# Conditioned normalisation, causal attention, GRU and feed-forward with residuals

A Trainium2 kernel in raw Bass, and a series of changes to it. Each change is traced through the code, then its result is given.

The attention phase runs over `NG` = 8 groups of `GT` = 4 tiles, each tile holding 4 batch rows of 32 steps on 128 partitions. The tensor engine writes scores, transposed probabilities, outputs and projections to PSUM. The vector, scalar and pool engines share the softmax, and `normalise` divides by the row sums. `transpose_attn`, `attn_out` and `project_out` pass each tile through `ps_m`, and a `residual` adds the projection to `xf` in SBUF and counts `x1_out`. When `x1_out` reaches 64, a 32-step GRU and the feed-forward output read `xf`. Each engine has its own instruction stream, and semaphore counts order the streams against one another.

## The inputs

The reference program's inputs, by name, type and shape:

~~~text
x: float32 [128, 32, 256]
cond_2048: float32 [128, 256]
L0_cond_rms_weight: float32 [256]
L0_cond_Wk: float32 [256, 256]
L0_cond_Wo: float32 [256, 256]
L0_cond_ln_gamma: float32 [256]
L0_cond_ln_beta: float32 [256]
L0_attn_W_attn: float32 [256, 768]
L0_attn_b_attn: float32 [768]
L0_attn_W_proj: float32 [256, 256]
L0_attn_b_proj: float32 [256]
L0_cond2_W_ih: float32 [256, 768]
L0_cond2_W_hh: float32 [256, 768]
L0_cond2_b_ih: float32 [768]
L0_cond2_b_hh: float32 [768]
L0_ffn_weight: float32 [256, 256]
L0_ffn_scale_weight: float32 [256]
L0_ffn_bias: float32 [256]
~~~

## The kernel

This version passes the check below. Parts that the changes do not touch are left out, as marked.

~~~python
from contextlib import ExitStack
import numpy as np
import concourse.bass as bass
from concourse import mybir
ALU = mybir.AluOpType
ACT = mybir.ActivationFunctionType
AX_X = mybir.AxisListType.X
F32 = mybir.dt.float32
I32 = mybir.dt.int32
F32R = mybir.dt.float32r
B, S, E = 128, 32, 256
NH, HD = 32, 8
NBLK = 8
P = 128
C = E // P
TB = P // S
GT = 4
GB = GT * TB
NG = B // GB
NT = B // TB
HG = 4
RH = 2
KH = P // RH // 8
NQ = NH // HG
HW = NQ // 2
GC = GT * P
GH = 2
TH = GT // GH
HT = TH * S
VW = NQ * HD
MASKED = -10000.0
EPS = 1e-6
SCALE = float(np.float32(1.0) / np.sqrt(np.float32(HD)))
QUADS = S // 4
CHAINS = ((0,), (1,), (2, 3, 4), (5, 6, 7))
CW = max(len(c) for c in CHAINS)
EARLY = 6
BY_POOL = range(NT - GT, NT - 1)
DMA = 16
LO_ROW = 32
MH = LO_ROW + GB
FILL_OFFSET = {("r", 0): 0, ("z", 0): 0, ("r", 1): 1, ("z", 1): 1, ("n", 0): 2, ("n", 1): 3}
V_GAMMA, V_BETA, V_BPROJ, V_FFNB, V_BIH, V_BHH, V_BQ, V_BK, V_BV = 0, 2, 4, 6, 8, 14, 20, 22, 24
NVEC = 26
R_Q, R_RMS, R_FSC = range(3)
NROW = 3
def shape_constants():
    q, k = np.arange(S)[:, None], np.arange(S)[None, :]
    causal = k <= q
    slope = 2.0 ** (-(8.0 / NH))
    fill = np.tile(np.where(causal, 0.0, MASKED - (k - q) * slope), (TB, 1))
    keep = np.tile(causal.astype(np.float32), (TB, 1))
    key = np.tile(np.exp((np.arange(S) - (S - 1)) * slope), P // S)[:, None]
# ... lines 54 to 62 left out
K_ID, K_FILL, K_KEEP, K_KEY, K_MEMBER = 0, P, P + S, P + 2 * S, P + 2 * S + 1
K_SHARE = K_MEMBER + MH
K_HEAD_KEY = K_SHARE + GC
NCONST = K_HEAD_KEY + HG
def adaln_attn_gru_ffn(nc, x_tok, x_feat, cond_t, wkwo, wqkv, wp, wih, whh, wf, vecs, rows, consts, v_dram, out):
    ctx = ExitStack()
    with ctx:
        def sb(name, shape, dt=F32):
            return ctx.enter_context(nc.sbuf_tensor(name, shape, dt))
        def sem(name):
            return ctx.enter_context(nc.semaphore(name))
# ... lines 74 to 87 left out
        cT = sb("cT", [CW, P])
        cmx = sb("cmx", [CW, GB])
        csum = sb("csum", [CW, GB])
        wcol = sb("wcol", [P, NG])
        ra = sb("ra", [P, MH])
        share_r = sb("share_r", [P, GC], F32R)
        proj_r = sb("proj_r", [P, E], F32R)
        st = sb("st", [P, GT, 6])
        mv = sb("mv", [P, GT, 2])
        rstd = sb("rstd", [P, GT])
        centre = sb("centre", [P, GT])
        minus_half = sb("minus_half", [P, GT])
        xo = sb("xo", [P, C, P])
        minus_one = sb("minus_one", [P, GT])
        carrier = sb("carrier", [P, 3])
        table_probe = sb("table_probe", [P, 1])
        eps_t = sb("eps_t", [P, GT])
        wqr = sb("wqr", [P, E])
        w_kwo = sb("w_kwo", [P, C, 2 * E])
        w_p, w_f = (sb(n, [P, C, E]) for n in ("w_p", "w_f"))
        w_ih = sb("w_ih", [P, C, 3 * E])
        w_hh = sb("w_hh", [P, C, 3 * E])
        vec = sb("vec", [P, NVEC])
        brz = sb("brz", [P, 4])
        row = sb("row", [P, NROW, E])
# ... lines 113 to 118 left out
        with ExitStack() as first_group_only:
            w_qkv = first_group_only.enter_context(nc.sbuf_tensor("w_qkv", [P, C, 3 * E], F32))
            kw_ahead = first_group_only.enter_context(nc.sbuf_tensor("kw_ahead", [P, NG + 1, E], F32))
            blkT_odd = first_group_only.enter_context(nc.sbuf_tensor("blkT_odd", [P, C, GB, NBLK], F32))
        w_ih_r = [sb(f"w_ih_r{k}", [P, C, 3 * E], F32R) for k in range(2)]
        w_f_r = [sb(f"w_f_r{k}", [P, C, E], F32R) for k in range(2)]
        with ExitStack() as attention_only:
            kbd = attention_only.enter_context(nc.sbuf_tensor("kbd", [P, C, KH, GC], F32))
            vbd = attention_only.enter_context(nc.sbuf_tensor("vbd", [P, HG + 1, GH, TB, TH * VW], F32))
            qn = attention_only.enter_context(nc.sbuf_tensor("qn", [P, 2, C, GC], F32))
            kn = attention_only.enter_context(nc.sbuf_tensor("kn", [P, C, GC], F32))
            vn = attention_only.enter_context(nc.sbuf_tensor("vn", [P, GH, HG, TH * VW], F32))
            sc = attention_only.enter_context(nc.sbuf_tensor("sc", [P, 2, NH * S], F32))
            pT = attention_only.enter_context(nc.sbuf_tensor("pT", [P, NQ, P], F32))
            xg = attention_only.enter_context(nc.sbuf_tensor("xg", [P, GT, E], F32))
            y = attention_only.enter_context(nc.sbuf_tensor("y", [P, GT, E], F32))
            masked = attention_only.enter_context(nc.sbuf_tensor("masked", [P, NH * S], F32))
# ... lines 136 to 144 left out
        Q_COLS, K_COLS, V_COLS = (slice(m * E, (m + 1) * E) for m in range(3))
# ... lines 146 to 151 left out
        ps_s = ctx.enter_context(nc.psum_tensor("ps_s", [P, 1024], F32))
        ps_t = ctx.enter_context(nc.psum_tensor("ps_t", [P, 1024], F32))
        ps_o = ctx.enter_context(nc.psum_tensor("ps_o", [P, 512], F32))
        ps_m = ctx.enter_context(nc.psum_tensor("ps_m", [P, 512], F32))
        ps_a = ctx.enter_context(nc.psum_tensor("ps_a", [P, 1024], F32))
# ... lines 157 to 220 left out
        sc_max = sem("sc_max")
        sc_sub = [sem("sc_sub_dve"), sem("sc_sub_pool")]
        sc_exp = sem("sc_exp")
        pt_mm = sem("pt_mm")
        pt_out = sem("pt_out")
        pv_mm = sem("pv_mm")
        den_inv = sem("den_inv")
        o_norm = sem("o_norm")
        ot_mm = sem("ot_mm")
        ot_out = sem("ot_out")
        x1_mm = sem("x1_mm")
        x1_out = sem("x1_out")
        xo_out = sem("xo_out")
        w_ready = sem("w_ready")
        g_r = sem("g_r")
        g_z = sem("g_z")
        g_n = sem("g_n")
        n_filled = sem("n_filled")
        s_r = sem("s_r")
        s_z = sem("s_z")
        zc_done = sem("zc_done")
        zh_done = sem("zh_done")
        rh_done = sem("rh_done")
        npre_done = sem("npre_done")
        n_done = sem("n_done")
# ... lines 246 to 262 left out
        def blkT(k):
            return (blkT_even, blkT_odd)[k % 2]
        def product_bank(k):
            return {0: ps_a[:, 0:512], 1: ps_m[:, :], 2: ps_t[:, 0:512], 3: ps_t[:, 512:1024],
                    4: ps_s[:, 512:1024], 5: ps_m[:, :]}.get(k, ps_a[:, 0:512])
        def block_keys(k):
            return kw_ahead[:, k % 2, :] if k else kw_first[:, 0, :]
        def block_outs(k):
            return kw_ahead[:, k + 1, :] if k else kw_first[:, 1, :]
        def keys_and_outs(k):
            return kw_ahead[:, k % 2:k + 2:k + 1 - k % 2, :] if k else kw_first[:, :, :]
        def x_group(g):
            return x_tok[bass.ds(g * GT, GT), :, :].rearrange("t p e -> p t e")
        def gate_bank(which, m):
            return {"r": ps_s, "z": ps_t, "n": ps_a}[which][:, m * 512:(m + 1) * 512]
        def slot_of(which, m, t):
            return (t - FILL_OFFSET[which, m]) % 4
        def gate_part(which, m, t):
            slot = slot_of(which, m, t)
            return gate_bank(which, m)[:, slot * B:(slot + 1) * B]
        def x_pair(x, c, u):
            return x[:, c, 2 * u * B:(2 * u + 2) * B]
        def step_pair(c, u):
            return xf[:, c, :, 2 * u:2 * u + 2, :].rearrange("p g t b -> p t g b")
        def halves(p):
            def view(a, h):
                return a[:, h * 512:(h + 1) * 512].rearrange("p (h k) -> p h k", k=S)
            return [(h, view(masked, h), view(sc[:, p, :], h), mx[:, p, h * NH // 2:(h + 1) * NH // 2])
                    for h in range(2)]
        @block.sync
        def _(sp):
            def load_x(k):
                sp.dma_start(xf[:, :, k, :, :].rearrange("p c t b -> p c (t b)"), x_feat[k]).then_inc(l_xf[k], DMA)
            load_x(0)
            sp.dma_start(w_kwo[:, :, :], wkwo).then_inc(l_kwo, DMA)
# ... lines 298 to 311 left out
            def load_k(k, half):
                cols = slice(half * TH * P, (half + 1) * TH * P)
                for h in range(KH):
                    sp.dma_start(kbd[h:P:KH, :, h, cols], kn[h:P:KH, :, cols]).then_inc(k_in[half], DMA)
            def save_v(k, half):
                sp.dma_start(v_dram[bass.ds(k, 1), half, :, :, :].rearrange("o h p n -> p (o h) n"),
                             vn[:, half, :, :]).then_inc(v_saved, DMA)
            def load_v(k, half):
                for h in range(HG):
                    sp.dma_start(vbd[32 * h:32 * h + 32, h, half, :, :],
                                 v_dram[bass.ds(k, 1), half, h, :, :].rearrange("o (b s) n -> s (o b) n", b=TB)
                                 ).then_inc(v_in[half], DMA)
# ... lines 324 to 357 left out
            def store(f, m):
                sp.wait_ge(f_out, 4 * C * f + 4 * m + 4)
                sp.dma_start(out[f, :, m, :], ost[:, f % 2, m, :]).then_inc(stored[f % 2][m], DMA)
            def store_last(half):
                f = QUADS - 1
                cols = slice(2 * half * B, (2 * half + 2) * B)
                sp.wait_ge(f_out, 4 * C * f + 4 * half + 4)
                sp.dma_start(out[f, :, :, cols], ost[:, f % 2, :, cols]).then_inc(stored[f % 2][half], DMA)
# ... lines 366 to 374 left out
        def _(pool):
            nc.gpsimd.memset(oT[:, :, :], 0.0).then_inc(warm_zeros, 1)
            nc.gpsimd.memset(minus_half[:, :], -0.5).then_inc(pool_consts, 1)
            nc.gpsimd.memset(minus_one[:, :], -1.0).then_inc(pool_consts, 1)
            nc.gpsimd.memset(eps_t[:, :], EPS).then_inc(pool_consts, 1)
            nc.gpsimd.memset(proj_r[:, :].bitcast(F32), 0.0).then_inc(proj_zero, 1)
            nc.gpsimd.memset(kbd[:, :, :, :], 0.0).then_inc(zeroed, 1)
            pool.wait_ge(pool_consts, 3)
            def inverse_std(k):
                pool.wait_ge(bn_done, 2 * k + 4)
                pool.wait_ge(y_done, GT * k)
                nc.gpsimd.tensor_tensor(rstd[:, :], mv[:, :, 1], eps_t[:, :], ALU.add).then_inc(eps_added, 1)
                nc.gpsimd.tensor_tensor(centre[:, :], mv[:, :, 0], minus_one[:, :], ALU.mult).then_inc(mean_neg, 1)
                pool.wait_ge(eps_added, k + 2)
                nc.gpsimd.tensor_tensor(rstd[:, :], rstd[:, :], minus_half[:, :], ALU.pow).then_inc(std_done, 1)
                pool.wait_ge(mean_neg, k)
                pool.wait_ge(std_done, k + 2)
                nc.gpsimd.tensor_tensor(centre[:, :], centre[:, :], rstd[:, :], ALU.mult).then_inc(centre_done, 1)
            def inverse_std_half(h):
                tiles = slice(h * TH, (h + 1) * TH)
                pool.wait_ge(eps_added, h + 1)
                nc.gpsimd.tensor_tensor(rstd[:, tiles], rstd[:, tiles], minus_half[:, tiles],
                                        ALU.pow).then_inc(std_done, 1)
            def inverse_rms(j):
                cols = slice(CHAINS[j][0], CHAINS[j][-1] + 1)
                pool.wait_ge(c_mean, j + 1)
                nc.gpsimd.tensor_tensor(rinv[:, cols], rinv[:, cols], minus_half[:, 0:len(CHAINS[j])],
                                        ALU.pow).then_inc(c_pow, 1)
            def block_sums(k):
                pool.wait_ge(l_xf[k], DMA)
                if k > 1:
                    pool.wait_ge(kw_mm, k - 1)
                for c in range(C):
                    if k > 1:
                        pool.wait_ge(blk_sum, C * (k - 1) + c + 1)
                    four = xf[:, c, k, :, :].rearrange("p (n a w) b -> p n a w b", a=2, w=2)
                    nc.gpsimd.tensor_tensor(blk_pair[:, c, :, :, :], four[:, :, :, 0, :], four[:, :, :, 1, :],
                                            ALU.add).then_inc(blk_half, 1)
                for c in range(C):
                    pool.wait_ge(blk_half, C * (k - 1) + c + 1)
                    nc.gpsimd.tensor_tensor(blkT(k)[:, c, :, :].rearrange("p b n -> p n b"), blk_pair[:, c, :, 0, :],
                                            blk_pair[:, c, :, 1, :], ALU.add).then_inc(blk_sum, 1)
            def fill_ones():
                ones = vbd[:, HG, :, :, :].rearrange("p f b (n d) -> p (f b n) d", d=HD)
                pool.wait_ge(vbd_zero, 1)
                pool.wait_ge(l_small, 3 * DMA)
                nc.gpsimd.tensor_copy(ones[:, :, 0:HG], head_key.unsqueeze(1).to_broadcast([P, GT * TB * NQ, HG])
                                      ).then_inc(zeroed, 1)
# ... lines 423 to 427 left out
            inverse_std_half(1)
            inverse_rms(1)
            block_sums(4)
            block_sums(5)
            fill_ones()
            inverse_rms(2)
            inverse_std(1)
            def softmax_shift(n):
                _, kept, shifted, m = halves(n % 2)[1]
                pool.wait_ge(sc_max, 2 * n + 2)
                nc.gpsimd.tensor_tensor(shifted, kept, m.unsqueeze(2).to_broadcast([P, NH // 2, S]),
                                        ALU.subtract).then_inc(sc_sub[1], 1)
            def residual(n, g, i):
                for c in range(C):
                    pool.wait_ge(xo_out, C * (n - BY_POOL[0]) + c + 1)
                    xs = xf[:, c, bass.ds(g, 1), :, i * TB:(i + 1) * TB].rearrange("p o t b -> p (o b) t")
                    nc.gpsimd.tensor_tensor(xs, xo[:, c, :].rearrange("p (b t) -> p b t", b=TB), xs,
                                            ALU.add).then_inc(x1_out, 1)
            def rest_of_gru_weights(i):
                w, w_r = (w_ih[:, i, :], [r[:, i, :] for r in w_ih_r]) if i < C else (
                    w_f[:, :, :], [r[:, :, :] for r in w_f_r])
                pool.wait_ge(w_hi, i + 1)
                nc.gpsimd.tensor_tensor(w_r[1], w, w_r[0], ALU.subtract).then_inc(w_lo, 1)
            softmax_shift(0)
            for g in range(NG):
                for i in range(GT):
                    n = GT * g + i
                    if i == 0 and g == 2:
                        inverse_rms(3)
                    if n + 1 < NT:
                        softmax_shift(n + 1)
                    if n - 1 in BY_POOL:
                        residual(n - 1, (n - 1) // GT, (n - 1) % GT)
                    if i == 1 and g + EARLY < NG:
                        block_sums(g + EARLY)
                    if i == 2 and g + 2 < NG:
                        inverse_std(g + 2)
                    if g == NG - 2 and i > 0:
                        rest_of_gru_weights(i - 1)
        @block.scalar
        def _(act):
            def copy_out(dst, src):
                return nc.scalar.activation(dst, src, ACT.Copy)
            def cond_out(k):
                act.wait_ge(kw_mm, k + 1)
                if k > 2:
                    act.wait_ge(kw_red, 2 * k - 2)
                copy_out(keys_and_outs(k), product_bank(k).rearrange("p (a e) -> p a e", a=2)).then_inc(kw_out, 1)
# ... lines 476 to 482 left out
            def cond_exp(j):
                rows_j = slice(0, len(CHAINS[j]))
                act.wait_ge(c_sub, j + 1)
                nc.scalar.activation(cT[rows_j, :], cT[rows_j, :], ACT.Exp).then_inc(c_exp, 1)
            def normalise_tokens(k, tiles=range(GT)):
                act.wait_ge(std_done, k + 2 if k else tiles[0] // TH + 1)
                act.wait_ge(centre_done, k + 2 if k else tiles[0] // TH + 1)
                for i in tiles:
                    nc.scalar.activation(y[:, i, :], y[:, i, :], ACT.Identity, bias=centre[:, i:i + 1],
                                         scale=rstd[:, i:i + 1]).then_inc(y_done, 1)
            def round_y(k, c):
                act.wait_ge(yt_mm, C * k + c + 1)
                copy_out(yT_r[0][:, c, :], ps_a[:, c * 512:(c + 1) * 512]).then_inc(yt_hi, 1)
            def q_chunk(k, m):
                act.wait_ge(q_mm, C * k + m + 1)
                if m == 0 and k >= 2:
                    act.wait_ge(sc_mm, 2 * GT * (k - 1))
                nc.scalar.activation(qn[:, k % 2, m, :], ps_a[:, m * GC:(m + 1) * GC], ACT.Identity,
                                     bias=bq[:, m:m + 1], scale=SCALE).then_inc(q_out, 1)
            def k_chunk(k, m):
                act.wait_ge(k_mm, C * k + m + 1)
# ... lines 504 to 506 left out
                nc.scalar.activation(kn[:, m, :], ps_a[:, m * GC:(m + 1) * GC], ACT.Identity,
                                     bias=b_qkv[:, C + m:C + m + 1], scale=1.0).then_inc(k_out, 1)
            def v_half(k, half):
                act.wait_ge(v_mm, 2 * k + half + 1)
                if half == 0:
                    act.wait_ge(v_saved, 2 * DMA * k)
                nc.scalar.activation(vn[:, half, :, :].rearrange("p h (t w) -> p t h w", t=TH),
                                     ps_a[:, half * 512:(half + 1) * 512].rearrange("p (t h w) -> p t h w", t=TH, h=HG),
                                     ACT.Identity, scale=key_factor).then_inc(v_out, 1)
            def softmax_exp(n, p):
                for h in range(2):
                    act.wait_ge(sc_sub[h], n + 1)
                    part = sc[:, p, h * 512:(h + 1) * 512]
                    nc.scalar.activation(part, part, ACT.Exp).then_inc(sc_exp, 1)
            def probs_out(n):
                for h in range(2):
                    act.wait_ge(pt_mm, 2 * n + h + 1)
                    act.wait_ge(pv_mm, n)
                    copy_out(pT[:, h * HW:(h + 1) * HW, :].rearrange("p q n -> p (q n)"),
                             ps_t[:, h * 512:(h + 1) * 512]).then_inc(pt_out, 1)
            def projection_out(n):
                act.wait_ge(x1_mm, n + 1)
                if n > BY_POOL[0]:
                    act.wait_ge(x1_out, C * n)
                for c in range(C):
                    nc.scalar.activation(xo[:, c, :], ps_m[:, E + c * P:E + (c + 1) * P], ACT.Identity,
                                         bias=b_out[:, c:c + 1], scale=1.0).then_inc(xo_out, 1)
            def attn_out(n):
                act.wait_ge(ot_mm, n + 1)
                copy_out(oT[:, :, :].rearrange("p c n -> p (c n)"), ps_m[:, 0:E]).then_inc(ot_out, 1)
            def round_weights(cols):
                for c in range(C):
                    nc.scalar.activation(w_qkv_r[0][:, c, cols], w_qkv[:, c, cols], ACT.Identity,
                                         scale=vec[:, V_GAMMA + c:V_GAMMA + c + 1]).then_inc(wqkv_hi, 1)
            act.wait_ge(warm_zeros, 1)
            copy_out(vbd[:, :, :, :, :].rearrange("p f h b n -> p (f h b) n"),
                     oT[:, 0, :].unsqueeze(1).to_broadcast([P, (HG + 1) * GH * TB, TH * VW])).then_inc(vbd_zero, 1)
            cond_out(0)
            act.wait_ge(l_small, 3 * DMA)
# ... lines 546 to 575 left out
            def tile_step(g, i):
# ... lines 577 to 590 left out
                if i == 1 and not last_group:
                    q_chunk(g + 1, 0)
                    q_chunk(g + 1, 1)
                if i == 1 and g + 2 < NG:
                    round_proj(g + 2, proj_ps)
                if i == 2 and not last_group:
                    v_half(g + 1, 0)
                    v_half(g + 1, 1)
                if i == 3 and g + 2 < NG:
                    normalise_tokens(g + 2)
                if i == 3 and g + EARLY < NG:
                    cond_out(g + EARLY)
                if n - 1 in BY_POOL:
                    projection_out(n - 1)
                if n + 1 < NT:
                    softmax_exp(n + 1, (n + 1) % 2)
                if g == NG - 2 and i <= C:
                    if i == 0:
                        act.wait_ge(wqkv_lo, 3 * C)
                        act.wait_ge(proj_mm, NG)
                        act.wait_ge(w_ready, 2)
                    if i < C:
                        copy_out(w_ih_r[0][:, i, :], w_ih[:, i, :]).then_inc(w_hi, 1)
                    else:
                        copy_out(w_f_r[0][:, :, :], w_f[:, :, :]).then_inc(w_hi, 1)
            for g in range(NG):
# ... lines 617 to 620 left out
            def sigmoid(t, gate):
                dst, mm, done, b0 = {"r": (rg, g_r, s_r, 0), "z": (zg, g_z, s_z, 2)}[gate]
                act.wait_ge(mm, t + 1)
                for c in range(C):
                    nc.scalar.activation(dst[:, c, :], gate_part(gate, c, t), ACT.Sigmoid,
                                         bias=brz[:, b0 + c:b0 + c + 1]).then_inc(done, 1)
            def candidate(t):
                for c in range(C):
                    act.wait_ge(npre_done, C * t + c + 1)
                    nc.scalar.activation(ng[:, c, :], npre[:, c, :], ACT.Tanh).then_inc(n_done, 1)
            def round_state(t):
                f, slot = t // 4, t % 4
                if slot == 0 and f >= 2:
                    act.wait_ge(f_mm, 2 * f - 2)
                act.wait_ge(h_done, C * t + C)
                copy_out(h_r[0][:, f % 2, :, slot * B:(slot + 1) * B], hT[:, t % 2, :, :]).then_inc(h_hi, 1)
            def round_input(u):
                for c in range(C):
                    copy_out(x_pair(x_r[0], c, u).rearrange("p (t g b) -> p t g b", t=2, g=NG), step_pair(c, u)
                             ).then_inc(x_hi, 1)
            act.wait_ge(x1_out, C * (B // TB))
            for u in range(2):
                round_input(u)
# ... lines 644 to 654 left out
        def _(dve):
            dve.wait_ge(l_xf[0], DMA)
            for c in range(C):
                nc.vector.tensor_reduce(blkT(0)[:, c, :, :].rearrange("p b n -> p n b"),
                                        xf[:, c, 0, :, :].rearrange("p (n w) b -> p n b w", w=S // NBLK),
                                        axis=AX_X, op=ALU.add).then_inc(blk_sum, 1)
            dve.wait_ge(l_small, 3 * DMA)
            nc.vector.tensor_tensor(wqr[:, :], row[:, R_Q, :], row[:, R_RMS, :], ALU.mult).then_inc(wq_done, 1)
            def cond_sums(k):
                keys, col = block_keys(k), slice(k, k + 1)
                dve.wait_ge(kw_out, k + 1)
                nc.vector.tensor_tensor_reduce(out=junk[:, 0, :], in0=keys, in1=keys, scale=1.0, scalar=0.0,
                                               op0=ALU.mult, op1=ALU.add, accum_out=ssq[:, col]).then_inc(kw_red, 1)
                nc.vector.tensor_tensor_reduce(out=junk[:, 1, :], in0=keys, in1=wqr[:, :], scale=1.0, scalar=0.0,
                                               op0=ALU.mult, op1=ALU.add, accum_out=dotq[:, col]).then_inc(kw_red, 1)
            def cond_mean(j):
                cols = slice(CHAINS[j][0], CHAINS[j][-1] + 1)
                dve.wait_ge(kw_red, 2 * CHAINS[j][-1] + 2)
                nc.vector.tensor_scalar(rinv[:, cols], ssq[:, cols], 1.0 / E, EPS, ALU.mult, ALU.add).then_inc(c_mean, 1)
            def cond_scores(j):
                cols = slice(CHAINS[j][0], CHAINS[j][-1] + 1)
                dve.wait_ge(c_pow, j + 1)
                nc.vector.tensor_tensor(cs[:, cols], dotq[:, cols], rinv[:, cols], ALU.mult).then_inc(c_dot, 1)
            def chain_rows(j):
                w = len(CHAINS[j])
                return (w, ps_o[0:w, 320:320 + P].rearrange("g (b n) -> g b n", n=NBLK),
                        cT[0:w, :].rearrange("g (b n) -> g b n", n=NBLK), cmx[0:w, :], csum[0:w, :])
            def cond_shift(j):
                w, row_ps, cTv, top, _ = chain_rows(j)
                dve.wait_ge(c_row, j + 1)
                nc.vector.tensor_reduce(top, row_ps, axis=AX_X, op=ALU.max).then_inc(c_max, 1)
                dve.wait_ge(c_max, j + 1)
                nc.vector.tensor_tensor(cTv, row_ps, top.unsqueeze(2).to_broadcast([w, GB, NBLK]),
                                        ALU.subtract).then_inc(c_sub, 1)
# ... lines 689 to 697 left out
            def keep_weights(j):
                dve.wait_ge(c_col, j + 1)
                nc.vector.tensor_copy(wcol[:, CHAINS[j][0]:CHAINS[j][-1] + 1],
                                      ps_o[:, 320 + P:320 + P + len(CHAINS[j])]).then_inc(weights_kept, 1)
# ... lines 702 to 709 left out
            def rest_of_proj(k, bank):
                dve.wait_ge(proj_hi, k + 1)
                nc.vector.tensor_tensor(proj_r[LO_ROW:MH, :], bank[LO_ROW:MH, :], proj_r[LO_ROW:MH, :],
                                        ALU.subtract).then_inc(proj_lo, 1)
# ... lines 714 to 721 left out
            def add_proj(k, banks):
                for h in range(2):
                    add_proj_half(k, h, banks)
            def token_stats_half(h):
# ... lines 726 to 736 left out
                dve.wait_ge(bn_done, 2 * h + 2)
                nc.vector.tensor_scalar(rstd[:, part], mv[:, part, 1], EPS, None, ALU.add).then_inc(eps_added, 1)
            def centre_half(h):
                part = slice(h * TH, (h + 1) * TH)
                dve.wait_ge(std_done, h + 1)
                nc.vector.scalar_tensor_tensor(centre[:, part], mv[:, part, 0], -1.0, rstd[:, part],
                                               ALU.mult, ALU.mult).then_inc(centre_done, 1)
            def token_stats(k):
                for i in range(GT):
                    dve.wait_ge(z_done, 2 * k + i // 2 + 1)
                    last = nc.vector.bn_stats(st[:, i, :], y[:, i, :])
                last.then_inc(bn_done, 1)
            def mean_and_variance(k):
                dve.wait_ge(bn_done, 2 * k + 3)
                nc.vector.memset(carrier[:, 2:3], 0.0)
                for i in range(GT):
                    last = nc.vector.bn_aggr(mv[:, i, :], st[:, i, :])
                last.then_inc(bn_done, 1)
# ... lines 755 to 760 left out
            def rest_of_y(k):
                for c in range(C):
                    dve.wait_ge(yt_hi, C * k + c + 1)
                    nc.vector.tensor_tensor(yT_r[1][:, c, :], ps_a[:, c * 512:(c + 1) * 512], yT_r[0][:, c, :],
                                            ALU.subtract).then_inc(yt_lo, 1)
            def all_biases():
                dve.wait_ge(beta_mm, 1)
                nc.vector.tensor_tensor(b_qkv[:, :], shift_ps, vec[:, V_BQ:V_BQ + 3 * C],
                                        ALU.add).then_inc(b_qkv_done, 1)
                dve.wait_ge(b_qkv_done, 1)
                nc.vector.tensor_scalar(bq[:, :], b_qkv[:, 0:C], SCALE, None, ALU.mult).then_inc(w_ready, 1)
# ... lines 772 to 780 left out
            def softmax_max(n, p):
                for h, kept, _, m in halves(p):
                    dve.wait_ge(sc_out, 2 * n + h + 1)
                    nc.vector.tensor_reduce(m, kept, axis=AX_X, op=ALU.max).then_inc(sc_max, 1)
            def softmax_shift(n, p):
                _, kept, shifted, m = halves(p)[0]
                dve.wait_ge(sc_max, 2 * n + 1)
                nc.vector.tensor_tensor(shifted, kept, m.unsqueeze(2).to_broadcast([P, NH // 2, S]),
                                        ALU.subtract).then_inc(sc_sub[0], 1)
            def normalise(n):
                dve.wait_ge(pv_mm, n + 1)
                o5 = ps_o[:, 0:NQ * 40].rearrange("p (q s d) -> p q s d", q=NQ, s=HG + 1)
                nc.vector.reciprocal(rden[:, :].rearrange("p (q s) -> p q s", s=HG),
                                     o5[:, :, HG, 0:HG]).then_inc(den_inv, 1)
                dve.wait_ge(den_inv, n + 1)
                nc.vector.tensor_tensor(
                    on[:, :].rearrange("p (s q d) -> p q s d", q=NQ, s=HG), o5[:, :, 0:HG, :],
                    rden[:, :].rearrange("p (q s) -> p q s", s=HG).unsqueeze(3).to_broadcast([P, NQ, HG, HD]),
                    ALU.mult).then_inc(o_norm, 1)
            def residual(n, g, i):
                dve.wait_ge(x1_mm, n + 1)
                for c in range(C):
                    xs = xf[:, c, bass.ds(g, 1), :, i * TB:(i + 1) * TB].rearrange("p o t b -> p (o b) t")
                    nc.vector.scalar_tensor_tensor(
                        xs, ps_m[:, E + c * P:E + (c + 1) * P].rearrange("p (b t) -> p b t", b=TB),
                        b_out[:, c:c + 1], xs, ALU.add, ALU.add).then_inc(x1_out, 1)
            dve.wait_ge(wq_done, 1)
            cond_sums(0)
            cond_mean(0)
# ... lines 810 to 833 left out
            nc.vector.tensor_tensor(b_out[:, :], bias_ps, vec[:, V_BPROJ:V_BPROJ + C],
                                    ALU.add).then_inc(b_out_done, 1)
            rest_of_weights(3, V_COLS)
            rest_of_proj(1, proj_ps_1)
# ... lines 838 to 847 left out
            def gru_constants():
                dve.wait_ge(l_gru, 4 * DMA)
                nc.vector.tensor_tensor(w_f[:, :, :], w_f[:, :, :], row[:, R_FSC, :].unsqueeze(1).to_broadcast([P, C, E]),
                                        ALU.mult).then_inc(w_ready, 1)
                nc.vector.tensor_tensor(brz[:, :], vec[:, V_BIH:V_BIH + 4], vec[:, V_BHH:V_BHH + 4],
                                        ALU.add).then_inc(w_ready, 1)
            def tile_step(g, i):
                n = GT * g + i
# ... lines 856 to 873 left out
                    keep_weights(2 + g // 2)
                if norm_ahead and i == 1:
                    select_blocks(g + 2)
                if norm_ahead and i == 2:
                    token_stats(g + 2)
                if n + 1 < NT:
                    softmax_max(n + 1, (n + 1) % 2)
                    softmax_shift(n + 1, (n + 1) % 2)
                if i == 0 and g in (0, 2):
                    cond_shift(2 + g // 2)
                if norm_ahead and i == 2:
                    mean_and_variance(g + 2)
                if n > 0 and n - 1 not in BY_POOL:
                    residual(n - 1, (n - 1) // GT, (n - 1) % GT)
                if g == 1 and i == 3:
                    gru_constants()
                if norm_ahead and i == 1:
                    rest_of_proj(g + 2, proj_ps)
            for g in range(NG):
                for i in range(GT):
                    tile_step(g, i)
            normalise(NT - 1)
            residual(NT - 1, NG - 1, GT - 1)
            def state(t):
                old, new = hT[:, (t + 1) % 2, :, :], hT[:, t % 2, :, :]
# ... lines 899 to 901 left out
                for c in range(C):
                    dve.wait_ge(s_r, C * t + c + 1)
                    nc.vector.scalar_tensor_tensor(rg[:, c, :], ps_o[:, c * B:(c + 1) * B],
                                                   vec[:, V_BHH + 4 + c:V_BHH + 5 + c], rg[:, c, :],
                                                   ALU.add, ALU.mult).then_inc(rh_done, 1)
                for c in range(C):
                    dve.wait_ge(rh_done, C * t + c + 1)
                    nc.vector.scalar_tensor_tensor(npre[:, c, :], gate_part("n", c, t),
                                                   vec[:, V_BIH + 4 + c:V_BIH + 5 + c], rg[:, c, :],
                                                   ALU.add, ALU.add).then_inc(npre_done, 1)
                dve.wait_ge(s_z, C * t + C)
                nc.vector.tensor_scalar(zc[:, :, :], zg[:, :, :], -1.0, 1.0, ALU.mult, ALU.add).then_inc(zc_done, 1)
                nc.vector.tensor_tensor(zh[:, :, :], zg[:, :, :], old, ALU.mult).then_inc(zh_done, 1)
                dve.wait_ge(zc_done, t + 1)
# ... lines 916 to 919 left out
                for c in range(C):
                    dve.wait_ge(nz_done, C * t + c + 1)
                    nc.vector.tensor_tensor(new[:, c, :], ng[:, c, :], zh[:, c, :], ALU.add).then_inc(h_done, 1)
            def rest_of_state(t):
                f, part = t // 4, slice(t % 4 * B, (t % 4 + 1) * B)
                dve.wait_ge(h_hi, t + 1)
                nc.vector.tensor_tensor(h_r[1][:, f % 2, :, part], hT[:, t % 2, :, :], h_r[0][:, f % 2, :, part],
                                        ALU.subtract).then_inc(h_lo, 1)
# ... lines 928 to 933 left out
            def emit_step(f, m, e, src):
                nc.vector.scalar_tensor_tensor(
                    ost[:, f % 2, m, e * B:(e + 1) * B].rearrange("p (g b) -> p g b", g=NG),
                    src.rearrange("p (g b) -> p g b", g=NG),
                    vec[:, V_FFNB + m:V_FFNB + m + 1], xf[:, m, :, 4 * f + e, :],
                    ALU.add, ALU.add).then_inc(f_out, 1)
            def emit(f, m):
                if f >= 2:
# ... lines 942 to 945 left out
            def emit_last(half, bank):
# ... lines 947 to 951 left out
                for m in range(C):
                    for e in range(2):
                        emit_step(f, m, 2 * half + e, bank[:, (2 * m + e) * B:(2 * m + e + 1) * B])
            dve.wait_ge(x1_out, C * (B // TB))
            for u in range(3):
                rest_of_input(u)
# ... lines 958 to 970 left out
        def _(pe):
# ... lines 972 to 978 left out
            def block_products(k):
                for c in range(C):
                    block_product(k, c)
            def cond_row(j):
                pe.wait_ge(c_dot, j + 1)
                nc.tensor.matmul(ps_o[0:len(CHAINS[j]), 320:320 + P], cs[:, CHAINS[j][0]:CHAINS[j][-1] + 1], ident,
                                 start=True, stop=True).then_inc(c_row, 1)
            def cond_col(j):
                w = len(CHAINS[j])
                pe.wait_ge(c_wt, j + 1)
                nc.tensor.matmul(ps_o[:, 320 + P:320 + P + w], cT[0:w, :], ident[0:w, 0:w],
                                 start=True, stop=True).then_inc(c_col, 1)
            def batch_proj(k, bank):
                pe.wait_ge(kw_out, k + 1)
                pe.wait_ge(ra_ready, k + 1)
                nc.tensor.matmul(bank, ra[:, :], block_outs(k), start=True, stop=True).then_inc(proj_mm, 1)
# ... lines 995 to 1102 left out
            def probs_v(n, g, i):
                pe.wait_ge(v_in[i // 2], HG * DMA * (g + 1))
                pe.wait_ge(pt_out, 2 * n + 2)
                for q in range(NQ):
                    for b in range(TB):
                        col = i % TH * VW + q * HD
                        last = nc.tensor.matmul(
                            ps_o[32 * b:32 * b + 32, q * 40:(q + 1) * 40], pT[:, q, 32 * b:32 * b + 32],
                            vbd[:, :, i // TH, b, col:col + HD],
                            start=True, stop=True, tile_position=(0, 32 * b))
                last.then_inc(pv_mm, 1)
            def transpose_attn(n):
                pe.wait_ge(o_norm, n + 1)
                if n - 1 in BY_POOL:
                    pe.wait_ge(xo_out, C * (n - BY_POOL[0]))
                for c in range(C):
                    last = nc.tensor.transpose(ps_m[:, c * P:(c + 1) * P], on[:, c * P:(c + 1) * P], ident)
                last.then_inc(ot_mm, 1)
            def project_out(n):
                pe.wait_ge(ot_out, n + 1)
                for m in range(C):
                    for c in range(C):
                        last = nc.tensor.matmul(ps_m[:, E + m * P:E + (m + 1) * P], w_p[:, c, m * P:(m + 1) * P],
                                                oT[:, c, :], start=(c == 0), stop=(c == C - 1))
                last.then_inc(x1_mm, 1)
            def keep_warm(products):
                for _ in range(products):
                    nc.tensor.matmul(warm_ps, oT[:, 0, :], oT[:, :, :].rearrange("p c n -> p (c n)"),
                                     start=True, stop=True)
# ... lines 1132 to 1234 left out
            GATE_COL = {"r": 0, "z": E, "n": 2 * E}
            def last_in_bank(gate, m, t):
                last = t
                while last + 1 < S and slot_of(gate, m, last + 1) != 0:
                    last += 1
                return last
# ... lines 1241 to 1256 left out
            def ffn(f, m):
                pe.wait_ge(h_lo, 4 * f + 4)
                if C * f + m > 0:
                    pe.wait_ge(f_out, 4 * (C * f + m))
                exact_product(ps_m[:, :], w_f_r, m * P, [h[:, f % 2, :, :] for h in h_r]).then_inc(f_mm, 1)
            def ffn_last(half, bank):
                f = QUADS - 1
# ... lines 1264 to 1285 left out
            from_state(0, (None,))
            pe.wait_ge(x1_out, C * (B // TB))
            from_input_exactly("r", 0).then_inc(g_r, 1)
            pe.wait_ge(pt_out, 2 * NT)
            from_state(0, ("z",), first=True)
            pe.wait_ge(w_lo, C + 1)
# ... lines 1292 to 1310 left out
def kernel(x, cond_2048, L0_cond_rms_weight, L0_cond_Wk, L0_cond_Wo, L0_cond_ln_gamma, L0_cond_ln_beta,
# ... lines 1312 to 1316 left out
    x, cond = a["x"], a["cond_2048"]
    wa, ba = a["L0_attn_W_attn"], a["L0_attn_b_attn"]
    def chunks(w):
        return w.reshape(C, P, -1).transpose(1, 0, 2)
    def qk_cols(w):
        return w.reshape(-1, RH, C, KH, HD).transpose(0, 2, 1, 4, 3).reshape(-1, E)
    def v_cols(w):
        return w.reshape(-1, NQ, HG, HD).transpose(0, 2, 1, 3).reshape(-1, E)
    def feature(v):
        return v.reshape(-1, P).T
    vecs = np.concatenate([feature(a[n]) for n in (
        "L0_cond_ln_gamma", "L0_cond_ln_beta", "L0_attn_b_proj", "L0_ffn_bias", "L0_cond2_b_ih", "L0_cond2_b_hh")]
        + [feature(qk_cols(ba[0:E])[0]), feature(qk_cols(ba[E:2 * E])[0]), feature(v_cols(ba[2 * E:])[0])], 1)
    rows = np.stack([cond[1], a["L0_cond_rms_weight"], a["L0_ffn_scale_weight"]])
    ins = {
        "x_tok": x.reshape(B * S // P, P, E),
        "x_feat": x.reshape(NG, GB, S, C, P).transpose(0, 4, 3, 2, 1).reshape(NG, P, C, S * GB),
        "cond_t": chunks(cond.T),
        "wkwo": np.concatenate([chunks(a["L0_cond_Wk"].T), chunks(a["L0_cond_Wo"].T)], 2),
        "wqkv": np.concatenate([chunks(qk_cols(wa[:, 0:E])), chunks(qk_cols(wa[:, E:2 * E])),
                                chunks(v_cols(wa[:, 2 * E:]))], 2),
        "wp": chunks(v_cols(a["L0_attn_W_proj"].T).T),
        "wih": chunks(a["L0_cond2_W_ih"]),
        "whh": chunks(a["L0_cond2_W_hh"]),
        "wf": chunks(a["L0_ffn_weight"].T),
        "vecs": vecs,
        "rows": np.broadcast_to(rows[None], (P, NROW, E)),
        "consts": shape_constants(),
    }
    nc = bacc.Bacc("TRN2", target_bir_lowering=False, num_devices=1)
    arrays, args = {}, []
    for name, v in ins.items():
        v = np.ascontiguousarray(v)
        arrays["in_" + name] = v
        args.append(nc.dram_tensor("in_" + name, v.shape, mybir.dt.from_np(v.dtype), kind="ExternalInput").ap())
    out = nc.dram_tensor("out_feat", (QUADS, P, C, 4 * B), F32, kind="ExternalOutput").ap()
    v_dram = nc.dram_tensor("v_dram", (NG, GH, HG, P, TH * VW), F32, kind="Internal").ap()
# ... lines 1354 to 1358 left out
~~~

## The check

Each version is built for the chip and then run in the instruction-level simulator with its race detector on. The run must end, and the outputs must be finite and agree with the reference within bounds. A version can fail by a data race (a PSUM bank conflict among them), a semaphore race, a deadlock, NaN or inf, wrong values, a read of memory that it has not written, or a refusal by the build. The simulator fills memory that was never written with NaN and refuses most reads of bytes that still belong to an earlier tile.

## Change 1, to the kernel above

~~~diff
--- before.py
+++ after.py
@@ -35,7 +35,6 @@
 CHAINS = ((0,), (1,), (2, 3, 4), (5, 6, 7))
 CW = max(len(c) for c in CHAINS)
 EARLY = 6
-BY_POOL = range(NT - GT, NT - 1)
 DMA = 16
 LO_ROW = 32
 MH = LO_ROW + GB
@@ -97,7 +96,6 @@
         rstd = sb("rstd", [P, GT])
         centre = sb("centre", [P, GT])
         minus_half = sb("minus_half", [P, GT])
-        xo = sb("xo", [P, C, P])
         minus_one = sb("minus_one", [P, GT])
         carrier = sb("carrier", [P, 3])
         table_probe = sb("table_probe", [P, 1])
@@ -230,7 +228,6 @@
         ot_out = sem("ot_out")
         x1_mm = sem("x1_mm")
         x1_out = sem("x1_out")
-        xo_out = sem("xo_out")
         w_ready = sem("w_ready")
         g_r = sem("g_r")
         g_z = sem("g_z")
@@ -437,12 +434,6 @@
                 pool.wait_ge(sc_max, 2 * n + 2)
                 nc.gpsimd.tensor_tensor(shifted, kept, m.unsqueeze(2).to_broadcast([P, NH // 2, S]),
                                         ALU.subtract).then_inc(sc_sub[1], 1)
-            def residual(n, g, i):
-                for c in range(C):
-                    pool.wait_ge(xo_out, C * (n - BY_POOL[0]) + c + 1)
-                    xs = xf[:, c, bass.ds(g, 1), :, i * TB:(i + 1) * TB].rearrange("p o t b -> p (o b) t")
-                    nc.gpsimd.tensor_tensor(xs, xo[:, c, :].rearrange("p (b t) -> p b t", b=TB), xs,
-                                            ALU.add).then_inc(x1_out, 1)
             def rest_of_gru_weights(i):
                 w, w_r = (w_ih[:, i, :], [r[:, i, :] for r in w_ih_r]) if i < C else (
                     w_f[:, :, :], [r[:, :, :] for r in w_f_r])
@@ -456,8 +447,6 @@
                         inverse_rms(3)
                     if n + 1 < NT:
                         softmax_shift(n + 1)
-                    if n - 1 in BY_POOL:
-                        residual(n - 1, (n - 1) // GT, (n - 1) % GT)
                     if i == 1 and g + EARLY < NG:
                         block_sums(g + EARLY)
                     if i == 2 and g + 2 < NG:
@@ -524,13 +513,6 @@
                     act.wait_ge(pv_mm, n)
                     copy_out(pT[:, h * HW:(h + 1) * HW, :].rearrange("p q n -> p (q n)"),
                              ps_t[:, h * 512:(h + 1) * 512]).then_inc(pt_out, 1)
-            def projection_out(n):
-                act.wait_ge(x1_mm, n + 1)
-                if n > BY_POOL[0]:
-                    act.wait_ge(x1_out, C * n)
-                for c in range(C):
-                    nc.scalar.activation(xo[:, c, :], ps_m[:, E + c * P:E + (c + 1) * P], ACT.Identity,
-                                         bias=b_out[:, c:c + 1], scale=1.0).then_inc(xo_out, 1)
             def attn_out(n):
                 act.wait_ge(ot_mm, n + 1)
                 copy_out(oT[:, :, :].rearrange("p c n -> p (c n)"), ps_m[:, 0:E]).then_inc(ot_out, 1)
@@ -600,8 +582,6 @@
                     normalise_tokens(g + 2)
                 if i == 3 and g + EARLY < NG:
                     cond_out(g + EARLY)
-                if n - 1 in BY_POOL:
-                    projection_out(n - 1)
                 if n + 1 < NT:
                     softmax_exp(n + 1, (n + 1) % 2)
                 if g == NG - 2 and i <= C:
@@ -883,7 +863,7 @@
                     cond_shift(2 + g // 2)
                 if norm_ahead and i == 2:
                     mean_and_variance(g + 2)
-                if n > 0 and n - 1 not in BY_POOL:
+                if n > 0:
                     residual(n - 1, (n - 1) // GT, (n - 1) % GT)
                 if g == 1 and i == 3:
                     gru_constants()
@@ -1113,8 +1093,6 @@
                 last.then_inc(pv_mm, 1)
             def transpose_attn(n):
                 pe.wait_ge(o_norm, n + 1)
-                if n - 1 in BY_POOL:
-                    pe.wait_ge(xo_out, C * (n - BY_POOL[0]))
                 for c in range(C):
                     last = nc.tensor.transpose(ps_m[:, c * P:(c + 1) * P], on[:, c * P:(c + 1) * P], ident)
                 last.then_inc(ot_mm, 1)
~~~

The change removes `xo`, `xo_out`, `projection_out` and the pool's `residual`, so the vector engine's `residual` handles every tile. Two things are to be checked: whether `project_out` overwrites `ps_m[:, E:]` only after the previous tile's vector `residual` has read it, and whether `x1_out` still reaches `C * (B // TB)` with each tile counted once.

`ps_m` is 512 fp32 columns, one 2 KiB bank. `transpose_attn(n)` writes columns 0 to 255 after `o_norm` reaches n + 1. `project_out(n)` writes columns 256 to 511 after `ot_out` reaches n + 1, which lies behind `ot_mm` and so behind the same `o_norm`. That count comes from `normalise(n)`. `normalise(NT - 1)` stands after the loop, so tiles are normalised one step late, and `normalise(n)` is issued behind the step n that holds `residual(n - 1, ...)`. The Trainium skill's PSUM page gives the vector queue as strict FIFO. When `o_norm` is n + 1, both reads of tile n - 1 are therefore over, for the transposes as well as for the projection. The removed `xo_out` wait guarded scalar reads that are gone too.

In the loop, `if n > 0:` holds for n = 1 to 31 and covers tiles 0 to 30, with `C` = 2 increments each: 62. `residual(NT - 1, NG - 1, GT - 1)` brings 64, which is `C * (B // TB)` = 2 × 32. The pool's increments are removed, so each tile is counted and added once.

Verdict: it passes the check.

Result: the version passed the check.

## Change 2, to the kernel above

~~~diff
--- before.py
+++ after.py
@@ -883,7 +883,7 @@
                     cond_shift(2 + g // 2)
                 if norm_ahead and i == 2:
                     mean_and_variance(g + 2)
-                if n > 0 and n - 1 not in BY_POOL:
+                if n > 0:
                     residual(n - 1, (n - 1) // GT, (n - 1) % GT)
                 if g == 1 and i == 3:
                     gru_constants()
~~~

The change drops the `BY_POOL` exclusion from the vector engine's `tile_step`, so its `residual` runs for every earlier tile while the pool's path stays in place. Two things are to be checked: whether each tile's projection is added to `xf` exactly once, and whether the counts of `x1_out` that `projection_out` and the later phases wait for still stand for the additions they need.

`BY_POOL` is `range(28, 31)`. At n = 29 the vector engine now calls `residual` for tile 28 and adds `ps_m[:, E:]` and `b_out` to its slice of `xf`. The scalar engine's `projection_out(28)` still copies the same sum to `xo`, and the pool adds `xo` to the same slice. Tiles 28, 29 and 30 are added twice.

The vector engine alone now raises `x1_out` by 2 × 32 = 64, and the pool adds 6 more. The count 58 that `projection_out(29)` awaits no longer shows that the pool has read `xo`, and 64 no longer shows that all additions are done.

An earlier break lies in the reads. `residual` for tile 28 waits for `x1_mm` at 29. `projection_out(28)` waits for the same 29 and skips `x1_out`, since 28 is not above `BY_POOL[0]`. One increment releases both, and each reads `ps_m` on 128 partitions. `ps_m` is one bank, and the Trainium skill's PSUM page counts two engines' reads there as a collision. The pool's second addition comes later, behind `xo_out`.

Verdict: it fails with a data race.

Result: the version failed with a data race.

~~~text
PsumBankConflict: PSUM bank conflict (core 0): Activation READ(ps_m) and the earlier DVE READ(ps_m) both use PSUM bank 5, partitions 0-31, and nothing orders them: the earlier instruction is DVE instruction #534 and engine Activation is only synchronized with DVE instructions through #525. Two engines may not access one 2048-byte PSUM bank within the same 32-partition quadrant at the same time, reads included and whether or not their bytes overlap (here partitions 0-127 on DVE and 0-127 on Activation): the bank is one single-ported RAM per partition and the hardware does not arbitrate. On trn2 the NEFF runs to completion and NRT reports TRAINIUM_NC_ERROR_TYPE_PSUM_COLLISION (NRT_EXEC_COMPLETED_WITH_ERR, code 1004), a colliding read can return corrupted data and a colliding Activation or DVE write is mostly dropped; measured for every pairing of a PE write, an Activation read or write and a DVE read or write in one block, clean across quadrants and across banks. Order the two with a semaphore wait, or put them on different banks. (neuron-cc's scheduler fences such pairs, in a pass concourse does not run; Tile serializes the accesses to each PSUM bank.)
[cut]
~~~

## Change 3, on top of change 1

~~~diff
--- before.py
+++ after.py
@@ -1313,7 +1313,7 @@
         "wkwo": np.concatenate([chunks(a["L0_cond_Wk"].T), chunks(a["L0_cond_Wo"].T)], 2),
         "wqkv": np.concatenate([chunks(qk_cols(wa[:, 0:E])), chunks(qk_cols(wa[:, E:2 * E])),
                                 chunks(v_cols(wa[:, 2 * E:]))], 2),
-        "wp": chunks(v_cols(a["L0_attn_W_proj"].T).T),
+        "wp": chunks(a["L0_attn_W_proj"]),
         "wih": chunks(a["L0_cond2_W_ih"]),
         "whh": chunks(a["L0_cond2_W_hh"]),
         "wf": chunks(a["L0_ffn_weight"].T),
~~~

The change passes `L0_attn_W_proj` to `wp` in its original row order instead of reordering its rows through `v_cols`. Two things are to be checked: whether the rows of `w_p` follow the feature order in which `normalise` writes `on` and `transpose_attn` hands it to `oT`, and whether the value biases ordered by `v_cols` in `vecs` meet their matching rows of `w_p` in `b_out`.

`normalise` writes `on` through `"p (s q d) -> p q s d"` with `NQ` = 8, `HG` = 4 and `HD` = 8, so the value of head 4q + s, element d, goes to column 64s + 8q + d. `transpose_attn` hands column 128c + p to partition p of chunk c, and `project_out` multiplies `oT[:, c, :]` by `w_p[:, c, ...]`. `chunks` puts row 128c + p of the host matrix there. Row j of `wp` must therefore belong to column j of `on`. `v_cols` gave that order, for it moves 32q + 8s + d to 64s + 8q + d. The unpermuted matrix keeps row 32q + 8s + d. Column 8 of `on` is head 4, while row 8 is head 1. The orders agree only where 24q = 56s, at heads 0 and 31, so 30 of 32 heads meet the wrong rows.

The value biases in `vecs` still pass through `v_cols`, so the same 30 heads are mismatched where `w_p` turns them into `b_out`. Shapes, counts and waits are unchanged, and the run ends with finite but wrong sums in every tile's `residual`.

Verdict: it gives wrong values.

Result: the version gave wrong values.

~~~text
output 0 (128, 32, 256): relative error 8.851e-01 (under 2e-2 is asked for); farthest at (19, 3, 148): -3.585524082183838 for 2.403939962387085
~~~

## Change 4, on top of change 1

~~~diff
--- before.py
+++ after.py
@@ -774,7 +774,7 @@
                                      o5[:, :, HG, 0:HG]).then_inc(den_inv, 1)
                 dve.wait_ge(den_inv, n + 1)
                 nc.vector.tensor_tensor(
-                    on[:, :].rearrange("p (s q d) -> p q s d", q=NQ, s=HG), o5[:, :, 0:HG, :],
+                    on[:, :].rearrange("p (q s d) -> p q s d", q=NQ, s=HG), o5[:, :, 0:HG, :],
                     rden[:, :].rearrange("p (q s) -> p q s", s=HG).unsqueeze(3).to_broadcast([P, NQ, HG, HD]),
                     ALU.mult).then_inc(o_norm, 1)
             def residual(n, g, i):
~~~

The change makes `normalise` write `on` with its columns ordered by `q`, `s`, `d` instead of `s`, `q`, `d`. Two things are to be checked: whether the new view of `on` has the shape of its operands and covers every column that `transpose_attn` reads, and whether the resulting feature order in `oT` matches the rows of `w_p`.

`o5[:, :, 0:HG, :]` has the shape [128, 8, 4, 8], and `rden` is broadcast to `[P, NQ, HG, HD]`, the same. The view `"p (q s d) -> p q s d"` of the 256 columns of `on` gives q = 8, s = 4 and d = 8. It matches its operands and covers each column once, so `transpose_attn` reads nothing unwritten, and `o_norm` still rises once per tile. The first place holds.

Head 4q + s, element d, now lands in column 32q + 8s + d. `transpose_attn` moves column 128c + p to `oT` at partition p, chunk c, and `project_out` contracts it with row 128c + p of `wp`. Those rows come from `v_cols(a["L0_attn_W_proj"].T).T`, whose `transpose(0, 2, 1, 3)` puts head 4q + s at row 64s + 8q + d. Column 8 now holds head 1, while row 8 belongs to head 4. The two orders meet only where 24q = 56s, at heads 0 and 31. The other 30 heads are multiplied by another head's weights, and `residual` adds these wrong projections to `xf` for every tile.

Verdict: it gives wrong values.

Result: the version gave wrong values.

~~~text
output 0 (128, 32, 256): relative error 8.661e-01 (under 2e-2 is asked for); farthest at (81, 0, 144): 3.2777750492095947 for -2.558871030807495
~~~

## Change 5, on top of change 1

~~~diff
--- before.py
+++ after.py
@@ -1304,7 +1304,7 @@
         return v.reshape(-1, P).T
     vecs = np.concatenate([feature(a[n]) for n in (
         "L0_cond_ln_gamma", "L0_cond_ln_beta", "L0_attn_b_proj", "L0_ffn_bias", "L0_cond2_b_ih", "L0_cond2_b_hh")]
-        + [feature(qk_cols(ba[0:E])[0]), feature(qk_cols(ba[E:2 * E])[0]), feature(v_cols(ba[2 * E:])[0])], 1)
+        + [feature(qk_cols(ba[0:E])[0]), feature(qk_cols(ba[E:2 * E])[0]), feature(ba[2 * E:])], 1)
     rows = np.stack([cond[1], a["L0_cond_rms_weight"], a["L0_ffn_scale_weight"]])
     ins = {
         "x_tok": x.reshape(B * S // P, P, E),
~~~

The change puts the value part of the attention bias into `vecs` in its original order instead of reordering it through `v_cols`. Two things are to be checked: whether the value entries of `b_qkv` line up with `shift_ps` and with the rows of `w_p` that form `b_out`, and whether `feature(ba[2 * E:])` fills the same columns from `V_BV` up to `NVEC`.

`all_biases` adds `shift_ps` to `vec[:, V_BQ:V_BQ + 3 * C]`, six columns of which the last two are the value part. The value columns of `wqkv` are built with `v_cols`, so a value channel j = 64s + 8q + d belongs to head 4q + s, and so does row j of `wp`. `feature(ba[2 * E:])` leaves the bias at 32q + 8s + d. Channel 8 then gets the bias of head 1, while its weights and its row of `w_p` belong to head 4. The orders agree only where 24q = 56s, at heads 0 and 31. The other 30 heads send their bias through another head's rows into `b_out`.

`ba[2 * E:]` has 256 entries, and `v_cols(...)[0]` also had 256. `reshape(-1, P).T` gives [128, 2] either way, so columns 24 and 25 are filled and `NVEC` = 26 holds. The build and every wait are untouched. `residual` adds `b_out[:, c:c + 1]` to every token, so the misplaced bias shifts all of `xf`, and the GRU and the output carry wrong values.

Verdict: it gives wrong values.

Result: the version gave wrong values.

~~~text
output 0 (128, 32, 256): relative error 1.189e-01 (under 2e-2 is asked for); farthest at (82, 21, 99): 1.2251362800598145 for 0.7751786708831787
~~~
